# A change to a kernel

A Trainium2 kernel in raw Bass. Each change is traced through the code before it is run; then its result is given, and at the end why.

## The inputs

From the reference program:

~~~python
kernel_name = 'mk_lm_tower_d2_tok_ids256_r4_93718d'
~~~

The reference program's inputs, by name, type and shape:

~~~text
x: int32 [32, 512]
L0_tok_freq_bands: float32 [32]
L0_tok_w1: float32 [64, 128]
L0_tok_b1: float32 [128]
L0_tok_gamma: float32 [128]
L0_tok_beta: float32 [128]
L0_tok_w2: float32 [128, 64]
L0_tok_b2: float32 [64]
L0_attn_w_qkv: float32 [64, 192]
L0_attn_b_qkv: float32 [192]
L0_attn_w_proj: float32 [64, 64]
L0_attn_b_proj: float32 [64]
L0_ffn_router_w: float32 [8, 64]
L0_ffn_w1: float32 [8, 64, 64]
L0_ffn_b1: float32 [8, 64]
L0_ffn_w2: float32 [8, 64, 64]
L0_ffn_b2: float32 [8, 64]
L1_attn_Wqkv: float32 [64, 192]
L1_attn_bqkv: float32 [192]
L1_ffn_Wr: float32 [64, 8]
L1_ffn_br: float32 [8]
L1_ffn_W1: float32 [8, 64, 64]
L1_ffn_b1: float32 [8, 64]
L1_ffn_g1: float32 [8, 64]
L1_ffn_be1: float32 [8, 64]
L1_ffn_m1: float32 [8, 64]
L1_ffn_v1: float32 [8, 64]
L1_ffn_W2: float32 [8, 64, 64]
L1_ffn_b2: float32 [8, 64]
L1_ffn_g2: float32 [8, 64]
L1_ffn_be2: float32 [8, 64]
L1_ffn_m2: float32 [8, 64]
L1_ffn_v2: float32 [8, 64]
L1_ffn_Wo: float32 [8, 64, 64]
L1_ffn_bo: float32 [8, 64]
~~~

## The kernel

This version passes the check below. Parts that the changes do not touch are left out, as marked.

~~~python
from contextlib import ExitStack
import math
import numpy as np
import concourse.bass as bass
from concourse import mybir
F32 = mybir.dt.float32
F32R = mybir.dt.float32r
BF16 = mybir.dt.bfloat16
I32 = mybir.dt.int32
ALU = mybir.AluOpType
ACT = mybir.ActivationFunctionType
AX = mybir.AxisListType.X
NB, T, D = 32, 512, 64
NP = NB // 2
NQ = NB // 4
HID = 2 * D
NF = D // 2
NE = 8
EP = NE // 2
NH, DH = 8, 8
HL = NH // 2
ROUTES = 32
W_OUT, W_TURNED = 18, 17
KW, DIL = 31, 2
TG = T // DIL
QT = 32
NT = TG // QT
# ... lines 28 to 46 left out
def constants():
# ... lines 48 to 74 left out
    for kind, tile in enumerate((0, 1, 2, NT - 1)):
        for r in range(QT):
            first = min(max(tile * QT + r - KW // 2, 0), TG - KW) - window_start(tile)
# ... lines 78 to 87 left out
    for slot in range(2):
# ... lines 89 to 94 left out
def allocate(nc, ctx):
    s = Buffers()
    def sb(name, shape, dt=F32):
        return ctx.enter_context(nc.sbuf_tensor(name, shape, dt))
    s.const = sb("const", [128, CONST_COLS])
# ... lines 100 to 125 left out
    at = 0
# ... lines 127 to 136 left out
    s.n_sq, s.n_var, s.n_ln, s.n_rstd, s.n_z, s.n_zero, *s.n_hop = [ctx.enter_context(nc.semaphore("n_s_" + x)) for x in (
# ... lines 138 to 155 left out
def const(s, name, rows=128):
    at, n = CONST_AT[name]
    return s.const[0:rows, at:at + n]
def col(s, name, k=0):
    return s.cols[:, COLS[name] + k:COLS[name] + k + 1]
# ... lines 161 to 165 left out
def later_loads(s, a):
    experts = lambda t, e: t.rearrange("p (e d) -> p e d", e=e)
    loads = []
    for e2 in range(2):
# ... lines 170 to 187 left out
        for m, first in enumerate((2 * D, D)):
# ... lines 189 to 194 left out
        for slot in range(2):
# ... lines 196 to 198 left out
        first = (2 * D, D)[e2]
# ... lines 200 to 202 left out
def prepare(nc, s, a):
    with ExitStack() as ctx:
        def sb(name, shape, dt=F32):
            return ctx.enter_context(nc.sbuf_tensor(name, shape, dt))
        def sem(name):
            return ctx.enter_context(nc.semaphore(name))
# ... lines 209 to 221 left out
        bias = sb("bias", [HID, NB])
# ... lines 223 to 225 left out
        ps = [ctx.enter_context(nc.psum_tensor(f"prep_ps{n}", [128, 512], F32)) for n in range(8)]
# ... lines 227 to 231 left out
        w1 = a["L0_tok_w1"]
# ... lines 233 to 374 left out
def nth(stage, pair):
    return NP * stage + pair + 1
def quad(stage, n):
    return NP // 4 * stage + n + 1
LAST = NP // 4 - 1
def square(nc, s, p):
    return nc.gpsimd.tensor_tensor(s.sq[p % 8][:], row(s.h, p), row(s.h, p), ALU.mult)
def variance(nc, s, n, bank, start=True, stop=True):
    at = CONST_AT["others"][0] + 6 - 2 * n
    for j in range(4):
        mm = nc.tensor.matmul(bank[32 * j:32 * j + 32, :], s.const[:, at:at + 32], s.sq[4 * (n % 2) + j][:], start=start, stop=stop, skip_group_check=True)
    return mm
# ... lines 387 to 399 left out
def done(n):
    return n + (1 + CREDITS)
def give_credits(eng, *semaphores):
    for sem in semaphores:
        eng.sem_inc(sem, CREDITS)
def row(t, n):
    return t[:, bass.ds(n, 1), :].rearrange("p a b -> p (a b)")
class Step:
    def __init__(self, turn, offset, unroll):
        self.turn, self.offset, self.unroll = turn, offset, unroll
        self.n = turn * unroll + offset
        self.k = offset % unroll
    def of(self, size):
        return self.turn * (self.unroll // size) + self.offset // size
# ... lines 414 to 416 left out
        for lead, stage in stages:
# ... lines 418 to 426 left out
        for lead, stage in stages:
            if k + lead < last * unroll:
                stage(Step(turns, k + lead, unroll))
def unrolled(count, unroll, *stages):
    most = max(lead for lead, _ in stages)
    for n in range(-most, count):
        for lead, stage in stages:
            if 0 <= n + lead < count:
                stage(Step((n + lead) // unroll, (n + lead) % unroll, unroll))
# ... lines 436 to 453 left out
def token_features(nc, s, a, windows):
    with ExitStack() as ctx:
        def sb(name, shape, n=2, dt=F32):
            return [ctx.enter_context(nc.sbuf_tensor(f"tf_{name}{k}", shape, dt)) for k in range(n)]
        def ps(name, shape, n):
            return [ctx.enter_context(nc.psum_tensor(f"tf_{name}{k}", shape, F32)) for k in range(n)]
        def sem(name):
            return ctx.enter_context(nc.semaphore("tf_" + name))
# ... lines 462 to 474 left out
        s_m, s_moved, s_z, s_g = [sem(x) for x in ("m", "moved", "z", "s_g")]
# ... lines 476 to 520 left out
        def _(te):
# ... lines 522 to 545 left out
            def hidden(q):
                te.wait_ge(s_moved, use["spread", q] + 1)
                if q >= 1:
                    te.wait_ge(s_g, 2 * q)
                for j in range(4):
                    r = slice(32 * j, 32 * j + 32)
                    nc.tensor.matmul(p_z[j // 2][:, j % 2, :], s.w1s[r, :], feat[q][r, :], start=True, stop=False, skip_group_check=True)
                for j in range(4):
                    r = slice(32 * j, 32 * j + 32)
                    mm = nc.tensor.matmul(p_z[j // 2][:, j % 2, :], bias_rows[r, q, :], rstd[r, :], start=False, stop=True, skip_group_check=True)
                    if j % 2 == 1:
                        mm.then_inc(s_z, 1)
# ... lines 558 to 593 left out
        def _(sc):
# ... lines 595 to 613 left out
            nc.scalar.activation(s.rstd[:, 0, :], p_var[:], ACT.Ln, bias=s.eps[:]).then_inc(s.n_ln, 1)
# ... lines 615 to 617 left out
        def _(ve):
            v = nc.vector
            def features(q):
                ve.wait_ge(s_part, q + 1)
                v.scalar_tensor_tensor(out=feat[q], in0=const(s, "sin"), scalar=s.phase[:, 1, q:q + 1], in1=part[q % 2],
                                       op0=ALU.mult, op1=ALU.add).then_inc(s_feat, 1)
            def products(q):
# ... lines 625 to 628 left out
                v.scalar_tensor_tensor(out=prod[q % 2], in0=q_bank(q), scalar=s.cross[:, q:q + 1], in1=feat[q],
                                       op0=ALU.add, op1=ALU.mult).then_inc(s_prod, 1)
# ... lines 631 to 634 left out
            v.tensor_reduce(offset[:], squared[:], AX, ALU.add).then_inc(s_offset, 1)
            ve.wait_ge(s_offset, 2)
            v.tensor_scalar(offset[:], offset[:], 1.0 / HID, LN_EPS, ALU.mult, ALU.add).then_inc(s_offset, 1)
# ... lines 638 to 642 left out
            v.tensor_copy(col(s, "tok_b2"), p_m[2][:, 0:1]).then_inc(s_fetched, 1)
# ... lines 644 to 652 left out
            def tokens(p):
                what = ("out", p)
                ve.wait_ge(s_m, use[what] + 1)
                v.tensor_scalar(row(s.h, p), bank(what)[:], col(s, "tok_b2"), None, ALU.add).then_inc(s_moved, 1)
            def turn(step):
# ... lines 658 to 677 left out
            kept = const(s, "kept")
            ve.wait_ge(s_x, 2)
            v.tensor_scalar(s.w_in[:], p_z[0][:, 0, :], kept, None, ALU.mult).then_inc(s_fetched, 1)
            ve.wait_ge(s_x, 3)
            v.tensor_copy(col(s, "a0_bp"), p_z[1][:, 1, 128:129]).then_inc(s_fetched, 1)
            v.tensor_scalar(s.a1_wvk.rearrange("p m d -> p (m d)"), p_z[1][:, 1, 0:128], kept, None, ALU.mult).then_inc(s_fetched, 1)
            turn_rows(nc, s.a1_bvk[:, 0:1, :], const(s, "reflect"), tmp[:, 0:1, :], total[:, W_TURNED + 1:W_TURNED + 2], s_turned, 2 * TURNED)
            ve.wait_ge(s_x, 4)
            v.tensor_scalar(s.moe_w1[:].rearrange("p e d -> p (e d)"), p_z[0][:, 1, :], kept, None, ALU.mult).then_inc(s_fetched, 1)
            ve.wait_ge(s_x, 5)
            v.tensor_scalar(s.f1_w1[:].rearrange("p e d -> p (e d)"), p_z[1][:, 0, :], kept, None, ALU.mult).then_inc(s_fetched, 1)
def window_buffers(nc, ctx):
    return [ctx.enter_context(nc.sbuf_tensor(f"na_v{k}", [128, 2 * NT, 2, HL, 18], F32)) for k in range(2)]
def neighbourhood_attention(nc, s, v):
    with ExitStack() as ctx:
        def sb(name, shape, dt=F32, n=2):
            return [ctx.enter_context(nc.sbuf_tensor(f"na_{name}{k}", shape, dt)) for k in range(n)]
        def ps(name, shape, n=1):
            return [ctx.enter_context(nc.psum_tensor(f"na_{name}{k}", shape, F32)) for k in range(n)]
        def sem(name):
            return ctx.enter_context(nc.semaphore("na_" + name))
# ... lines 699 to 713 left out
        def _(pool):
# ... lines 715 to 728 left out
            def after(at):
                p = at.n
                pool.wait_ge(s_h, done(p))
                if p >= 8:
                    pool.wait_ge(s.n_var, quad(1, p // 4 - 2))
                square(nc, s, p).then_inc(s.n_sq, 1)
# ... lines 735 to 754 left out
        def _(sp):
            sp.wait_ge(s.n_hop[0], hop_done(0, 0))
            for p in range(NP):
                if p >= 4:
                    sp.wait_ge(s.n_z, nth(0, p - 4))
                spread(sp, s, 0, p, 0)
            for n in range(NP // 4):
                sp.wait_ge(s.n_rstd, quad(1, n))
                hop(sp, s, 1, n)
                if n < NP // 4 - 1:
                    sp.wait_ge(s.n_hop[n], hop_done(1, n))
                    for p in range(4 * n, 4 * n + 4):
                        sp.wait_ge(s.n_z, nth(1, p - 4))
                        spread(sp, s, 1, p, n)
        @block.tensor
        def _(te):
            give_credits(te, s_q, s_k, s_v, s_score, s_et, s_o, s_ot, s_out)
            def keys(at):
                if at.k == 0:
                    j = at.of(2)
                    te.wait_ge(s.n_z, nth(0, j))
                    te.wait_ge(s_vd, done(2 * j - 2))
                    te.wait_ge(s_otd, done(j - 3))
                    nc.tensor.matmul(p_m[:], s.a0_wqk[:, 1, :], row(s.z, j), start=True, stop=True).then_inc(s_k, 1)
            def queries(at):
                if at.k == 1:
# ... lines 781 to 783 left out
                    nc.tensor.matmul(p_m[:], s.a0_wqk[:, 0, :], row(s.z, j), start=True, stop=True).then_inc(s_q, 1)
# ... lines 785 to 790 left out
            def window_values(at):
# ... lines 792 to 802 left out
                for t in range(NT):
                    first = par + DIL * window_start(t)
# ... lines 805 to 809 left out
            def turn(at):
# ... lines 811 to 820 left out
            def project(at):
# ... lines 822 to 827 left out
            def scores(at):
# ... lines 829 to 846 left out
            def transposes(b):
                def stage(at):
                    te.wait_ge(s_e, done(2 * at.n + b))
                    te.wait_ge(s_etd, done(2 * at.n + b - 1))
                    for c in range(GROUPS // 2):
                        mm = nc.tensor.transpose(p_t[:, c, :], e[b][:, 2 * c:2 * c + 2, :].rearrange("p h w -> p (h w)"), const(s, "ident"))
                    mm.then_inc(s_et, 1)
                return stage
            def values(b):
                def stage(at):
                    j, par = at.of(2), at.k
                    te.wait_ge(s_etd, done(2 * at.n + b))
                    te.wait_ge(s_on, done(at.n - 1))
                    if b == 0:
                        te.wait_ge(s_vd, done(at.n))
                    for f in range(2):
                        for half in range(2):
                            for c2 in range(2):
                                hp = 2 * f + c2
                                at_col = ((half * 2 + b) * HL + hp) * 18
                                for t in range(4):
                                    mm = nc.tensor.matmul(p_o[QT * t:QT * t + QT, at_col:at_col + 18],
                                                          et[b][:, (f * 2 + half) * 2 + c2, QT * t:QT * t + QT],
                                                          v[j % 2][:, par * NT + 4 * half + t, b, hp, :], start=True, stop=True, skip_group_check=True)
                    mm.then_inc(s_o, 1)
                return stage
            def spreads(at):
                if at.n % 8 == 7:
                    n = at.n // 8
                    te.wait_ge(s.n_sq, nth(1, 4 * n + 3))
                    te.wait_ge(s_otd, done(min(4 * n + 4, NP - 1)))
                    variance(nc, s, n, p_m).then_inc(s.n_var, 1)
# ... lines 879 to 882 left out
        def _(sc):
# ... lines 884 to 889 left out
            def fetch_queries(at):
                if at.k == 1:
# ... lines 892 to 894 left out
                    nc.scalar.activation(q[j % 2][:], p_m[:].rearrange("p (t two) -> p two t", two=2), ACT.Identity, bias=col(s, "a0_bq")).then_inc(s_qd, 1)
            def fetch_keys(at):
                if at.k == 0:
# ... lines 898 to 900 left out
                    nc.scalar.activation(kk[j % 2][:], p_m[:].rearrange("p (t two) -> p two t", two=2), ACT.Identity, bias=col(s, "a0_bk")).then_inc(s_kd, 1)
# ... lines 902 to 916 left out
            def exponential(b):
                def stage(at):
                    sc.wait_ge(s_diff, done(2 * at.n + b))
                    nc.scalar.activation(e[b], e[b], ACT.Exp, scale=float(DH) ** -0.5).then_inc(s_e, 1)
                return stage
            def fetch(b):
                def stage(at):
                    sc.wait_ge(s_et, done(2 * at.n + b))
                    sc.wait_ge(s_o, done(2 * (at.n - 1) + b))
                    nc.scalar.activation(et[b][:], p_t[:], ACT.Copy).then_inc(s_etd, 1)
                return stage
            def fetch_output(at):
                if at.k == 1:
# ... lines 930 to 932 left out
                    nc.scalar.activation(ot[j % 2].rearrange("p a b -> p (a b)"), p_m[:], ACT.Copy).then_inc(s_otd, 1)
            def deviations(at):
                if at.n % 8 == 7:
                    n = at.n // 8
                    sc.wait_ge(s.n_var, quad(1, n))
                    sc.wait_ge(s.n_z, nth(0, NP - 1))
                    nc.scalar.activation(s.rstd[:, n, :], p_m[:], ACT.Ln, bias=s.eps[:]).then_inc(s.n_ln, 1)
                    sc.wait_ge(s.n_ln, 2 + n)
                    nc.scalar.activation(s.rstd[:, n, :], s.rstd[:, n, :], ACT.Exp, scale=-0.5).then_inc(s.n_rstd, 1)
            unrolled(TURNS, 2, (4, fetch_even_values), (6, fetch_queries), (3, fetch(1)), (4, exponential(0)),
                     (6, fetch_keys), (4, fetch_odd_values), (4, exponential(1)), (4, fetch(0)), (2, fetch_output), (0, deviations))
        @block.vector
        def _(ve):
            give_credits(ve, s_max, s_diff, s_rden, s_on, s_h)
            def maximum(b):
                def stage(at):
                    ve.wait_ge(s_score, done(at.n))
                    scored = p_s[b][:].rearrange("p f a (h w) -> p (f a h) w", w=WIN)
                    nc.vector.tensor_reduce(rowmax[b][:], scored, AX, ALU.max).then_inc(s_max, 1)
                    ve.wait_ge(s_max, done(2 * at.n + b))
                    ve.wait_ge(s_et, done(2 * (at.n - 1) + b))
                    nc.vector.tensor_tensor(e[b], scored, rowmax[b][:].unsqueeze(2).broadcast_to([128, GROUPS, WIN]), ALU.subtract).then_inc(s_diff, 1)
                return stage
# ... lines 956 to 965 left out
            def residual(at):
                if at.k == 1:
                    j = at.of(2)
                    ve.wait_ge(s_out, done(j))
                    h = row(s.h, j).rearrange("p (t two) -> p two t", two=2)
                    nc.vector.scalar_tensor_tensor(out=h, in0=p_m[:].rearrange("p (two t) -> p two t", two=2), scalar=col(s, "a0_bp"),
                                                   in1=h, op0=ALU.add, op1=ALU.add).then_inc(s_h, 1)
            unrolled(TURNS, 2, (4, maximum(0)), (4, maximum(1)), (3, normalise), (1, residual))
def fetch_swapped(sp, s, p):
    half = [slice(0, 64), slice(64, 128)]
    for x in range(2):
        sp.dma_start(s.swapped[p % 2][half[x], :], row(s.z, p)[half[1 - x], :]).then_inc(s.n_swapped[p % 2], 16)
def mixture_of_experts(nc, s):
    with ExitStack() as ctx:
        def sb(name, shape, dt=F32, n=2):
            return [ctx.enter_context(nc.sbuf_tensor(f"me_{name}{k}", shape, dt)) for k in range(n)]
        def ps(name, shape, n=1):
            return [ctx.enter_context(nc.psum_tensor(f"me_{name}{k}", shape, F32)) for k in range(n)]
        PAIRS = 4
        groups = PAIRS * 4 * 2
        logits_t = sb("logits_t", [128, T], n=1)[0]
        logits, best, masked, picked, weights = [sb(x, [128, groups, NE], n=1)[0] for x in ("logits", "best", "masked", "picked", "weights")]
        high, middle = [sb(x, [128, groups, NE], BF16, n=1)[0] for x in ("high", "middle")]
# ... lines 989 to 1009 stand in the diff
        def _(pool):
            nc.gpsimd.memset(ct_in[:], 0.0).then_inc(s_zero, 1)
            give_credits(pool, s_hz)
            def rescale(stage, p):
                pool.wait_ge(s.n_bc[p % 4], spread_done(stage, p))
                scaled(nc.gpsimd, s, p).then_inc(s.n_z, 1)
            def after(at):
                p = at.n
                if p < 4:
                    rescale(1, 4 * LAST + p)
# ... lines 1020 to 1025 stand in the diff
                pool.wait_ge(s_hz, done(2 * p))
                nc.gpsimd.tensor_tensor(row(s.h, p), row(s.h, p), odd[at.k][:], ALU.add).then_inc(s_hz, 1)
                pool.wait_ge(s_hz, done(2 * p + 1))
# ... lines 1029 to 1034 stand in the diff
            sp.wait_ge(s.n_hop[LAST], hop_done(1, LAST))
            for p in range(4 * LAST, NP):
                sp.wait_ge(s.n_z, nth(1, p - 4))
                spread(sp, s, 1, p, LAST)
            sp.wait_ge(s.n_rstd, quad(2, 1))
            for n in range(2):
                hop(sp, s, 2, n)
            for p in range(8):
                if p % 4 == 0:
                    sp.wait_ge(s.n_hop[p // 4], hop_done(2, p // 4))
                sp.wait_ge(s.n_z, nth(2, p - 4))
                spread(sp, s, 2, p, p // 4)
            for p in range(2):
                sp.wait_ge(s.n_z, nth(2, p))
                fetch_swapped(sp, s, p)
        @block.tensor
        def _(te):
            give_credits(te, s_t, s_w1, s_c, s_w2, s_rl, s_rt)
            def logits_of(at):
                c = at.of(16)
                if at.k == 0:
                    if c == 1:
                        te.wait_ge(s_route, linked_to(0, 1))
                    if c >= 2:
                        te.wait_ge(s_ct, done(2 * (c - 2) + 1))
                    te.wait_ge(s.n_z, nth(1, PAIRS * c + PAIRS - 1))
                    for j in range(PAIRS):
                        mm = nc.tensor.matmul(p_r[32 * j:32 * j + 32, :], s.moe_wr[:, 0:32], row(s.z, PAIRS * c + j), start=True, stop=True, skip_group_check=True)
                    mm.then_inc(s_rl, 1)
                if at.k == 1:
                    te.wait_ge(s_lt, done(c))
                    for tile in range(4):
                        mm = nc.tensor.transpose(p_r[:, tile * 128:tile * 128 + 128], logits_t[:, tile * 128:tile * 128 + 128], const(s, "ident"))
                    mm.then_inc(s_rt, 1)
            def turn(at):
                if at.k % 8 == 0:
                    c, part = at.of(16), at.k // 8
                    te.wait_ge(s_ctin, done(c))
                    if part == 0 and c < LAST:
                        te.wait_ge(s_route, linked_to(c + 1, 1))
                    else:
                        te.wait_ge(s_ct, done(2 * c + part - 1))
                    if part == 1 and c > 0:
                        te.wait_ge(s_copied, done(c - 1))
                    for t in range(4):
                        mm = nc.tensor.transpose(p_r[:, t * 128:t * 128 + 128], ct_in[:, t, part, :, :, :].rearrange("p b j n -> p (b j n)"), const(s, "ident"))
                    mm.then_inc(s_t, 1)
            def first(at):
                slot, ep = where(at)
                te.wait_ge(s_g, done(2 * at.n - 2))
                if ep == 0:
                    te.wait_ge(s.n_z, nth(1, at.of(4)))
                for b in range(2):
                    for e2 in range(2):
                        mm = nc.tensor.matmul(hidden(at.n, b)[half[e2], :], s.moe_w1[half[b], 2 * ep + e2, :], row(s.z, at.of(4))[half[b], :],
                                              start=True, stop=True, skip_group_check=True)
                mm.then_inc(s_w1, 1)
            def expand(at):
# ... lines 1093 to 1099 stand in the diff
                        mm = nc.tensor.matmul(p_c[half[e2], b, :], s.pick[half[b], slot, ep, half[e2]], routes[half[b], :],
                                              start=True, stop=True, skip_group_check=True)
                mm.then_inc(s_c, 1)
            def second(at):
                slot, ep = where(at)
                routes = ct[at.of(8) % 2]
# ... lines 1106 to 1111 stand in the diff
                for e2 in range(2):
                    for b in range(2):
                        mm = nc.tensor.matmul(p_y[half[b], e2, :], s.moe_w2[half[e2], ep, :], gw[at.k % 2][half[e2], b, :],
                                              start=(ep == 0 and b != e2), stop=(ep == EP - 1), skip_group_check=True)
                mm.then_inc(s_w2, 1)
            def spreads(at):
                if at.n % 16 == 1 and at.n > 16:
                    n = at.n // 16 - 1
# ... lines 1120 to 1130 stand in the diff
                    sc.wait_ge(s_rl, done(c))
                    sc.wait_ge(s_rt, done(c - 1))
                    nc.scalar.activation(logits_t[:], p_r[:], ACT.Copy).then_inc(s_lt, 1)
                if at.k == 9:
                    sc.wait_ge(s_gap, done(c))
                    nc.scalar.activation(gap[:], gap[:], ACT.Tanh, scale=0.5).then_inc(s_tanh, 1)
# ... lines 1137 to 1145 stand in the diff
                    i = at.of(4)
                    sc.wait_ge(s_w2, done(at.n))
                    sc.wait_ge(s_hz, done(2 * (i - 2) + 1))
                    nc.scalar.activation(odd[slot][:], p_y[:, 1, :], ACT.Copy).then_inc(s_odd, 1)
            def fetch(at):
# ... lines 1151 to 1157 stand in the diff
                    n = at.n // 16 - 1
                    sc.wait_ge(s.n_var, quad(2, n))
                    sc.wait_ge(s.n_z, nth(1, 4 * n + 3))
                    nc.scalar.activation(s.rstd[:, n, :], p_r[:], ACT.Copy).then_inc(s_copied, 1)
                    if n == 1:
                        sc.wait_ge(s_copied, done(n))
                        sc.wait_ge(s.n_z, nth(1, NP - 1))
# ... lines 1165 to 1171 stand in the diff
            ve.sem_inc(s_route, LINKS * CREDITS)
            ve.wait_ge(s_zero, 1)
            v = nc.vector
            def wide(x):
                return x[:].unsqueeze(2).broadcast_to([128, groups, NE])
            def router(at):
# ... lines 1178 to 1187 left out
                if at.k == 2:
                    ve.wait_ge(s_rt, done(c))
                    linked(v.tensor_copy(logits[:].rearrange("p (g b) e -> p g (b e)", b=2),
                                         p_r[:].rearrange("p (g n) -> p g n", n=32)[:, :, 0:2 * NE]))
# ... lines 1192 to 1204 left out
                if at.k == 6:
                    link(7)
                    linked(v.scalar_tensor_tensor(out=masked[:], in0=best[:], scalar=-3.0e38, in1=logits[:], op0=ALU.mult, op1=ALU.add))
# ... lines 1208 to 1223 left out
                if at.k == 12:
                    ve.wait_ge(s_tanh, done(c))
                    linked(v.tensor_scalar(w_best[:], gap[:], 0.5, 0.5, ALU.mult, ALU.add))
                    link(14)
                    linked(v.tensor_scalar(w_next[:], gap[:], -0.5, 0.5, ALU.mult, ALU.add))
                    link(15)
                    linked(v.tensor_tensor(best[:], best[:], wide(w_best), ALU.mult))
                if at.k == 13:
# ... lines 1232 to 1234 left out
                    linked(v.tensor_tensor(weights[:], best[:], picked[:], ALU.add))
                if at.k == 14:
# ... lines 1237 to 1239 left out
                    ve.wait_ge(s_t, done(c * 2 - 1))
# ... lines 1241 to 1247 left out
                    for b in range(2):
                        ins = v.tensor_tensor(parts[:, :, b, :, 2 * NE:3 * NE], by_place(weights)[:, :, b], by_place(middle)[:, :, b], ALU.subtract)
                    linked(ins)
                    link(22)
                    ve.sem_inc(s_ctin, 1)
            def weigh(at):
# ... lines 1254 to 1265 stand in the diff
            unrolled(EP * NP, 16, (3, weigh), (2, residual), (AHEAD, router))
CHUNK = 128
CHUNKS = T // CHUNK
def decayed_attention(nc, s):
    with ExitStack() as ctx:
        def sb(name, shape, n=2):
            return [ctx.enter_context(nc.sbuf_tensor(f"da_{name}{k}", shape, F32)) for k in range(n)]
        def ps(name, shape):
            return ctx.enter_context(nc.psum_tensor("da_" + name, shape, F32))
# ... lines 1275 to 1279 left out
        p_qk, p_v, p_s, p_w, p_y = ps("pqk", [128, 2, T]), ps("pv", [128, 2, T]), ps("ps", [128, 2, T]), ps("pw", [128, T]), ps("py", [128, T])
        s_zero, s_qk, s_qkd, s_v, s_vd, s_qd, s_s, s_sm, s_w, s_st, s_state, s_y, s_h = [
            ctx.enter_context(nc.semaphore("da_" + x)) for x in ("zero", "qk", "qkd", "v", "vd", "s_qd", "s", "s_sm", "w", "st", "state", "y", "h")]
        block = ctx.enter_context(nc.Block())
# ... lines 1284 to 1287 left out
        def _(sp):
            def fetch(at):
                if at.n >= 2:
                    sp.wait_ge(s_qk, done(at.n - 2))
                    sp.wait_ge(s.n_z, nth(2, at.n))
                    fetch_swapped(sp, s, at.n)
            def former(at):
                if at.n < 4:
                    for p in (8 + 2 * at.n, 9 + 2 * at.n):
                        if p == 8:
                            sp.wait_ge(s.n_rstd, quad(2, LAST))
                            for n in (2, 3):
                                hop(sp, s, 2, n)
                        if p % 4 == 0:
                            sp.wait_ge(s.n_hop[p // 4], hop_done(2, p // 4))
                        sp.wait_ge(s.n_z, nth(2, p - 4))
                        spread(sp, s, 2, p, p // 4)
            def normal(p):
# ... lines 1306 to 1310 left out
                sp.wait_ge(s.n_z, nth(3, p - 4))
                spread(sp, s, 3, p, n)
            def after(at):
                if at.n >= 5:
                    normal(at.n - 5)
            unrolled(NP, 2, (2, fetch), (0, former), (0, after))
            normal(NP - 5)
            sp.wait_ge(s.n_rstd, quad(3, LAST))
            hop(sp, s, 3, LAST)
# ... lines 1320 to 1325 stand in the diff
                pool.wait_ge(s_y, done(at.n - 2))
                nc.gpsimd.tensor_tensor(qd[at.k][:].rearrange("p (c n) -> p c n", c=CHUNKS - 1),
                                        q[at.k][:, CHUNK:].rearrange("p (c n) -> p c n", c=CHUNKS - 1),
                                        const(s, "chunk_q").unsqueeze(1).broadcast_to([128, CHUNKS - 1, CHUNK]), ALU.mult).then_inc(s_qd, 1)
            def after(at):
                p = at.n
                pool.wait_ge(s_h, done(p))
                if p >= 8:
                    pool.wait_ge(s.n_var, quad(3, p // 4 - 2))
                square(nc, s, p).then_inc(s.n_sq, 1)
# ... lines 1336 to 1340 left out
            def former(at):
                if at.n < 4:
                    for p in (8 + 2 * at.n, 9 + 2 * at.n):
                        pool.wait_ge(s.n_bc[p % 4], spread_done(2, p))
                        scaled(nc.gpsimd, s, p).then_inc(s.n_z, 1)
            unrolled(NP, 2, (1, decayed_queries), (0, former), (0, after))
            normal(NP - 6)
            normal(NP - 5)
# ... lines 1349 to 1356 stand in the diff
                te.wait_ge(s.n_z, nth(2, at.n))
                te.wait_ge(s_qkd, done(at.n - 1))
                for x in range(2):
                    for b in range(2):
                        z = row(s.z, at.n) if b == x else swapped[k][:]
                        mm = nc.tensor.matmul(p_qk[half[b], x, :], s.a1_wqk[half[x], :], z[half[x], :], start=True, stop=True, skip_group_check=True)
                mm.then_inc(s_qk, 1)
                te.wait_ge(s_vd, done(at.n - 1))
                for c in range(CHUNKS):
                    for b in range(2):
                        mm = nc.tensor.matmul(p_v[:, b, chunk(c)], row(s.z, at.n)[half[b], chunk(c)], s.a1_wvk[half[b], :, :].rearrange("p a b -> p (a b)"),
                                              start=True, stop=True, skip_group_check=True)
                mm.then_inc(s_v, 1)
            def scores(at):
# ... lines 1371 to 1383 left out
            def outputs(at):
# ... lines 1385 to 1387 left out
                if at.n == 0:
                    te.wait_ge(s.n_rstd, quad(2, LAST))
                if at.n >= 5:
                    te.wait_ge(s.n_rstd, quad(3, (at.n - 5) // 4))
                for c in range(CHUNKS):
                    for b in range(2):
                        nc.tensor.matmul(p_y[half[b], chunk(c)], v[k][:, b, c, :], sm[k][:, b, c, :], start=(c == 0), stop=False, skip_group_check=True)
                te.wait_ge(s_st, done(at.n))
                te.wait_ge(s_qd, done(at.n))
                for c in range(1, CHUNKS):
                    mm = nc.tensor.matmul(p_y[:, chunk(c)], state[:, c - 1, :], qd[k][:, chunk(c - 1)], start=False, stop=(c == CHUNKS - 1), skip_group_check=True)
                mm.then_inc(s_y, 1)
            def spreads(n, last):
                te.wait_ge(s_h, done(last))
                te.wait_ge(s.n_sq, nth(3, 4 * n + 3))
                variance(nc, s, n, p_y).then_inc(s.n_var, 1)
# ... lines 1404 to 1410 stand in the diff
            sc.preload_act_table_set("natural_log_exp_and_others")
            give_credits(sc, s_qkd)
            def former():
                sc.wait_ge(s.n_var, quad(2, LAST))
                nc.scalar.activation(s.rstd[:, 2, :], s.rstd[:, 2, :], ACT.Ln, bias=s.eps[:])
                nc.scalar.activation(s.rstd[:, LAST, :], p_y[:], ACT.Ln, bias=s.eps[:]).then_inc(s.n_ln, 1)
                sc.wait_ge(s.n_ln, 7)
                nc.scalar.activation(s.rstd[:, 2:4, :], s.rstd[:, 2:4, :], ACT.Exp, scale=-0.5).then_inc(s.n_rstd, 2)
            def fetch(at):
                k = at.k
                sc.wait_ge(s_qk, done(at.n))
                sc.wait_ge(s_s, done(at.n - 2))
                sc.wait_ge(s_qd, done(at.n - 2))
                nc.scalar.activation(q[k][:], p_qk[:, 0, :], ACT.Identity, bias=col(s, "a1_bq"))
                nc.scalar.activation(kk[k][:], p_qk[:, 1, :], ACT.Identity, bias=col(s, "a1_bk")).then_inc(s_qkd, 1)
            def deviations(n):
                sc.wait_ge(s.n_var, quad(3, n))
                sc.wait_ge(s.n_z, nth(2, NP - 1))
                nc.scalar.activation(s.rstd[:, n, :], p_y[:], ACT.Ln, bias=s.eps[:]).then_inc(s.n_ln, 1)
                sc.wait_ge(s.n_ln, 8 + n)
                nc.scalar.activation(s.rstd[:, n, :], s.rstd[:, n, :], ACT.Exp, scale=-0.5).then_inc(s.n_rstd, 1)
            def after(at):
                if at.n >= 5 and at.n % 4 == 1:
                    deviations((at.n - 5) // 4)
            former()
            unrolled(NP, 2, (1, fetch), (0, after))
            deviations(NP // 4 - 1)
        @block.vector
        def _(ve):
            give_credits(ve, s_vd, s_sm, s_st, s_h)
            ve.sem_inc(s_state, 2 * CREDITS)
            def values(at):
                k = at.k
                ve.wait_ge(s_v, done(at.n))
                ve.wait_ge(s_y, done(at.n - 2))
                fetched = p_v[:].rearrange("p b (c m d) -> p m (b c) d", c=CHUNKS, m=2)
                bias = [s.a1_bvk[:, m, :].unsqueeze(1).broadcast_to([128, 2 * CHUNKS, D]) for m in range(2)]
                nc.vector.tensor_tensor(v[k][:].rearrange("p b c d -> p (b c) d"), fetched[:, 0], bias[0], ALU.add)
                nc.vector.scalar_tensor_tensor(out=kd[k][:].rearrange("p b c d -> p (b c) d"), in0=fetched[:, 1], scalar=const(s, "chunk_k"), in1=bias[1],
                                               op0=ALU.mult, op1=ALU.add).then_inc(s_vd, 1)
# ... lines 1451 to 1456 left out
            def states(at):
# ... lines 1458 to 1462 left out
                for j in range(1, CHUNKS - 1):
                    ve.wait_ge(s_state, 2 * at.n + (2 * CREDITS + j))
                    for b in range(2):
                        ins = nc.vector.scalar_tensor_tensor(out=state[half[b], j, half[b]], in0=state[half[b], j - 1, half[b]], scalar=float(np.float32(ALPHA)) ** CHUNK,
                                                             in1=p_w[half[b], D * j:D * j + D], op0=ALU.mult, op1=ALU.add)
                    ins.then_inc(s_state if j < CHUNKS - 2 else s_st, 1)
            def residual(at):
                ve.wait_ge(s_y, done(at.n))
                nc.vector.tensor_tensor(row(s.h, at.n), p_y[:], row(s.h, at.n), ALU.add).then_inc(s_h, 1)
            ve.wait_ge(s_zero, 1)
            unrolled(NP, 2, (0, decay), (0, states), (1, values), (0, residual))
def soft_router(nc, s):
    with ExitStack() as ctx:
        def sb(name, shape):
            return ctx.enter_context(nc.sbuf_tensor("sr_" + name, shape, F32))
# ... lines 1478 to 1480 left out
        ps = [ctx.enter_context(nc.psum_tensor(f"sr_p{k}", [128, 4, 128], F32)) for k in range(6)]
        p_sums = ctx.enter_context(nc.psum_tensor("sr_psums", [128, T], F32))
        p_scale = ctx.enter_context(nc.psum_tensor("sr_pscale", [128, T], F32))
        s_p, s_v, s_a, s_z, s_scale = [ctx.enter_context(nc.semaphore("sr_" + x)) for x in ("pe", "dve", "act", "z", "scale")]
# ... lines 1485 to 1487 left out
        def _(sp):
            sp.wait_ge(s.n_hop[LAST], hop_done(3, LAST))
            for p in ENDS:
                sp.wait_ge(s.n_z, nth(3, p - 4))
# ... lines 1492 to 1498 left out
        def _(te):
# ... lines 1500 to 1514 left out
            for ep in range(EP):
                te.wait_ge(s_a, ep + 3)
                nc.tensor.matmul(ps[5][:].rearrange("p a b -> p (a b)"), s.f1_wdup[:, ep, :, :].rearrange("p a b -> p (a b)"), s.f1_w[:, ep, :],
                                 start=(ep == 0), stop=(ep == EP - 1)).then_inc(s_p, 1)
        @block.scalar
        def _(sc):
            sc.preload_act_table_set("natural_log_exp_and_others")
            sc.wait_ge(s_p, 1)
            nc.scalar.activation(sums[:], p_sums[:], ACT.Copy).then_inc(s_a, 1)
            sc.wait_ge(s_v, 3)
            nc.scalar.activation(w[:], logits[:], ACT.Exp).then_inc(s_a, 1)
            for ep in range(EP):
                sc.wait_ge(s_p, 5 + 4 * (ep + 1))
                nc.scalar.activation(s.f1_w[:, ep, :], ps[1 + ep][:].rearrange("p a b -> p (a b)"), ACT.Copy).then_inc(s_a, 1)
            sc.wait_ge(s_p, 25)
            nc.scalar.activation(s.f1_r, ps[5][:].rearrange("p a b -> p (a b)"), ACT.Copy).then_inc(s_a, 1)
        @block.vector
        def _(ve):
# ... lines 1533 to 1541 left out
            w2 = s.f1_w2[:].rearrange("p a b -> p (a b)")
# ... lines 1543 to 1555 left out
def soft_experts(nc, s, out):
    with ExitStack() as ctx:
        def sb(name, shape, n=2):
            return [ctx.enter_context(nc.sbuf_tensor(f"se_{name}{k}", shape, F32)) for k in range(n)]
        def ps(name, shape, n=1):
            return [ctx.enter_context(nc.psum_tensor(f"se_{name}{k}", shape, F32)) for k in range(n)]
        swapped = sb("zswap", [128, T])
        a1, a2 = sb("a1", [128, 2, T]), sb("a2", [128, 2, T])
        odd, res, rows = sb("odd", [128, T]), sb("res", [128, T]), sb("rows", [128, 2, 4, D])
        total, along, first_of = [sb(x, [128, 4, 2]) for x in ("total", "along", "first")]
        p_1, p_2, p_y, p_t = ps("p1", [128, T], 3), ps("p2", [128, 2, T])[0], ps("py", [128, 2, T])[0], ps("pt", [128, T])[0]
        s_w1, s_a1, s_w2, s_a2, s_wo, s_shifted, s_even, s_odd, s_res, s_t, s_rows, *s_zin = [
            ctx.enter_context(nc.semaphore("se_" + x)) for x in (
                "w1", "s_a1", "w2", "s_a2", "wo", "shifted", "s_even", "s_odd", "s_res", "t", "s_rows", "zin0", "zin1")]
        s_total, s_along, s_first = [ctx.enter_context(nc.semaphore("se_" + x)) for x in ("s_total", "s_along", "s_first")]
        s_out = [ctx.enter_context(nc.semaphore(f"se_out{k}")) for k in range(2)]
# ... lines 1572 to 1574 left out
        def hidden(n, e2):
            return p_1[(2 * n + e2) % 3]
        half = [slice(0, 64), slice(64, 128)]
        @block.gpsimd
        def _(pool):
            for p in range(NP):
                nc.gpsimd.tensor_tensor(row(s.h, p), row(s.h, p), s.f1_r, ALU.add).then_inc(s_shifted, 1)
        @block.tensor
        def _(te):
            give_credits(te, s_w1, s_w2, s_wo, s_t)
            def first(at):
                slot, ep = where(at)
                if ep == 0:
                    te.wait_ge(s_zin[slot], at.of(8) * 32 + 32)
# ... lines 1589 to 1594 left out
                mm.then_inc(s_w1, 1)
            def second(at):
# ... lines 1597 to 1603 left out
                mm.then_inc(s_w2, 1)
            def third(at):
                _, ep = where(at)
                te.wait_ge(s_a2, done(at.n))
                if ep == 0:
                    te.wait_ge(s_even, done(at.of(4) - 1))
                    te.wait_ge(s_odd, done(at.of(4) - 1))
# ... lines 1611 to 1615 left out
            def turn(at):
                slot, ep = where(at)
                if ep == EP - 1:
# ... lines 1619 to 1623 left out
                    mm.then_inc(s_t, 1)
            unrolled(EP * NP, 8, (3, first), (2, second), (1, third), (0, turn))
        @block.scalar
        def _(sc):
            give_credits(sc, s_a1, s_odd)
            def relu(at):
                _, ep = where(at)
                sc.wait_ge(s_w1, done(at.n))
                sc.wait_ge(s_w2, done(at.n - 2))
                for e2 in range(2):
                    nc.scalar.activation(a1[at.k % 2][:, e2, :], hidden(at.n, e2)[:], ACT.Relu,
                                         scale=col(s, "f1_g1", 2 * ep + e2), bias=col(s, "f1_be1", 2 * ep + e2)).then_inc(s_a1, 1)
            def fetch_odd(at):
                slot, ep = where(at)
                if ep == EP - 1:
                    sc.wait_ge(s_wo, done(at.n))
                    sc.wait_ge(s_res, done(at.of(4) - 2))
                    nc.scalar.activation(odd[slot][:], p_y[:, 1, :], ACT.Copy).then_inc(s_odd, 1)
            unrolled(EP * NP, 8, (0, fetch_odd), (3, relu))
        @block.vector
        def _(ve):
            give_credits(ve, s_a2, s_even, s_res, s_total, s_along, s_first, s_rows)
            def weigh(at):
                _, ep = where(at)
                ve.wait_ge(s_w2, done(at.n))
# ... lines 1649 to 1652 left out
            def residual(at):
                slot, ep = where(at)
                if ep == EP - 1:
# ... lines 1656 to 1658 left out
                    ve.wait_ge(s_t, done(i - 2))
                    nc.vector.tensor_tensor(res[slot][:], p_y[:, 0, :], row(s.h, i), ALU.add).then_inc(s_even, 1)
                    ve.wait_ge(s_even, done(i))
                    ve.wait_ge(s_odd, done(i))
                    nc.vector.tensor_tensor(res[slot][:], res[slot][:], odd[slot][:], ALU.add).then_inc(s_res, 1)
            def turned(i):
                return p_t[:].rearrange("p (t b c) -> p t b c", t=4, b=2)
            def sums(at):
                slot, ep = where(at)
                if ep == EP - 1:
                    i = at.of(4)
                    ve.wait_ge(s_t, done(i))
                    v.tensor_reduce(total[slot][:], turned(i), AX, ALU.add).then_inc(s_total, 1)
                    ve.wait_ge(s_total, done(i))
                    v.scalar_tensor_tensor(out=along[slot][:], in0=turned(i)[:, :, :, 0], scalar=MIRROR_FIRST / MIRROR - 1.0, in1=total[slot][:],
                                           op0=ALU.mult, op1=ALU.add).then_inc(s_along, 1)
                    ve.wait_ge(s_along, done(2 * i))
                    v.tensor_scalar(along[slot][:], along[slot][:], MIRROR * MIRROR, None, ALU.mult).then_inc(s_along, 1)
            def turn_back(at):
                slot, ep = where(at)
                if ep == EP - 1:
                    i = at.of(4)
                    ve.wait_ge(s_along, done(2 * i + 1))
                    ve.wait_ge(s_out[slot], at.of(8) * 16 + 16)
                    v.scalar_tensor_tensor(out=first_of[slot][:], in0=along[slot][:], scalar=-MIRROR_FIRST / MIRROR, in1=turned(i)[:, :, :, 0],
                                           op0=ALU.mult, op1=ALU.add).then_inc(s_first, 1)
                    v.tensor_tensor(rows[slot][:].rearrange("p b t c -> p t b c"), turned(i),
                                    along[slot][:].unsqueeze(3).broadcast_to([128, 4, 2, D]), ALU.subtract).then_inc(s_first, 1)
                    ve.wait_ge(s_first, done(2 * i + 1))
                    v.tensor_copy(rows[slot][:, :, :, 0].rearrange("p b t -> p t b"), first_of[slot][:]).then_inc(s_rows, 1)
# ... lines 1689 to 1691 left out
        def _(sp):
            for x in s_out:
                sp.sem_inc(x, 16)
            def fetch(at):
                k, z = at.k, row(s.z, at.n)
                sp.wait_ge(s_w1, done(EP * at.n - (EP + 1)))
# ... lines 1698 to 1736 left out
~~~

## The check

Each version is built for the chip and then run in the instruction-level simulator with its race detector on. The run must end, and the outputs must be finite and agree with the reference within bounds. A version can fail by a data race, a semaphore race, a deadlock, NaN or inf, wrong values, a read of memory that it has not written, or a refusal by the build. The simulator fills memory that was never written with NaN and refuses most reads of bytes that still belong to an earlier tile.

## Change 1, to the kernel above

~~~diff
--- before.py
+++ after.py
@@ -989,21 +989,26 @@
         first_of, second_of, top, gap, w_best, w_next = [sb(x, [128, groups], n=1)[0] for x in ("first", "second", "top", "gap", "wbest", "wnext")]
         ct_in = sb("ctin", [128, 4, 2, 2, 2, ROUTES], n=1)[0]
         ct, ct_parts = sb("ct", [128, T]), sb("ct_parts", [128, T], BF16)
-        g = [s.z[:, NP + 2 * n:NP + 2 * n + 2, :] for n in range(4)]
+        AHEAD_G, BEHIND_G, LAST_AHEAD = 9, 4, 42
+        g = [s.z[:, NP + 2 * n:NP + 2 * n + 2, :] for n in range(7)]
         gw, even, odd = sb("gw", [128, 2, T]), sb("even", [128, T]), sb("odd", [128, T])
         p_1, p_c, p_y, p_r = ps("p1", [128, T], 3), ps("pc", [128, 2, T])[0], ps("py", [128, 2, T])[0], ps("pr", [128, T])[0]
         s_rl, s_lt, s_rt, s_route, s_gap, s_tanh, s_ctin, s_copied = [ctx.enter_context(nc.semaphore("me_" + x)) for x in (
             "rl", "lt", "rt", "route", "gap", "tanh", "s_ctin", "copied")]
         LINKS = 21
         AHEAD = 24
-        s_zero, s_hz, s_t, s_ct, s_w1, s_c, s_g, s_gw, s_w2, s_even, s_odd = [
-            ctx.enter_context(nc.semaphore("me_" + x)) for x in ("zero", "hz", "t", "ct", "w1", "c", "g", "gw", "w2", "s_even", "s_odd")]
+        s_zero, s_hz, s_t, s_ct, s_parts, s_w1, s_c, s_g, s_gw, s_w2, s_even, s_odd = [
+            ctx.enter_context(nc.semaphore("me_" + x)) for x in ("zero", "hz", "t", "ct", "s_parts", "w1", "c", "g", "gw", "w2", "s_even", "s_odd")]
         block = ctx.enter_context(nc.Block())
         half = [slice(0, 64), slice(64, 128)]
         def where(at):
             return at.k // EP % 2, at.k % EP
         def hidden(n, b):
             return p_1[(2 * n + b) % 3]
+        def while_ahead(stage):
+            return lambda at: stage(at) if at.n <= LAST_AHEAD else None
+        def when_behind(stage):
+            return lambda at: stage(at) if at.n > LAST_AHEAD else None
         def linked_to(c, m):
             return LINKS * c + LINKS * CREDITS + m
         @block.gpsimd
@@ -1020,6 +1025,8 @@
                 if 10 <= p < 14:
                     rescale(2, 2 * (p - 10))
                     rescale(2, 2 * (p - 10) + 1)
+                if p == NP - 1:
+                    return
                 pool.wait_ge(s_even, done(p))
                 nc.gpsimd.tensor_tensor(row(s.h, p), row(s.h, p), even[at.k][:], ALU.add).then_inc(s_hz, 1)
                 pool.wait_ge(s_odd, done(p))
@@ -1029,6 +1036,10 @@
                 if p >= 8:
                     pool.wait_ge(s.n_var, quad(2, p // 4 - 2))
                 square(nc, s, p).then_inc(s.n_sq, 1)
+                if p == NP - 2:
+                    nc.gpsimd.tensor_scalar(even[1][:], row(s.z, NP - 1), const(s, "kept"), None, ALU.mult).then_inc(s_hz, 1)
+                    pool.wait_ge(s_hz, done(2 * p + 2))
+                    nc.gpsimd.tensor_tensor(row(s.h, NP - 1), row(s.h, NP - 1), even[1][:], ALU.add).then_inc(s_hz, 1)
             unrolled(NP, 2, (0, after))
         @block.sync
         def _(sp):
@@ -1093,7 +1104,7 @@
                 slot, ep = where(at)
                 routes = ct_parts[at.of(8) % 2]
                 if at.k % 8 == 0:
-                    te.wait_ge(s_ct, done(at.of(8)))
+                    te.wait_ge(s_parts, done(at.of(8)))
                 te.wait_ge(s_gw, done(at.n - 1))
                 for b in range(2):
                     for e2 in range(2):
@@ -1106,6 +1117,7 @@
                 if ep == 0:
                     te.wait_ge(s_even, done(at.of(4) - 1))
                     te.wait_ge(s_odd, done(at.of(4) - 1))
+                    te.wait_ge(s_ct, done(at.of(8)))
                     for b in range(2):
                         nc.tensor.matmul(p_y[half[b], b, :], s.moe_b2[half[b], slot, :], routes[half[b], :], start=True, stop=False, skip_group_check=True)
                 te.wait_ge(s_gw, done(at.n))
@@ -1120,11 +1132,11 @@
                     te.wait_ge(s.n_sq, nth(2, 4 * n + 3))
                     te.wait_ge(s_ct, done(2 * n + 2))
                     variance(nc, s, n, p_r).then_inc(s.n_var, 1)
-            unrolled(EP * NP, 16, (4, turn), (6, first), (3, expand), (2, second), (AHEAD, logits_of), (0, spreads))
+            unrolled(EP * NP, 16, (4, turn), (AHEAD_G, while_ahead(first)), (BEHIND_G, when_behind(first)), (3, expand), (2, second), (AHEAD, logits_of), (0, spreads))
         @block.scalar
         def _(sc):
             sc.preload_act_table_set("gelu_and_others")
-            give_credits(sc, s_ct, s_g, s_lt, s_tanh, s_copied, s_odd)
+            give_credits(sc, s_ct, s_parts, s_g, s_lt, s_tanh, s_copied, s_odd)
             def router(at):
                 c = at.of(16)
                 if at.k == 0:
@@ -1137,9 +1149,9 @@
             def gelu(at):
                 _, ep = where(at)
                 sc.wait_ge(s_w1, done(at.n))
-                sc.wait_ge(s_gw, done(at.n - 4))
+                sc.wait_ge(s_gw, done(at.n - 7))
                 for b in range(2):
-                    nc.scalar.activation(g[at.n % 4][:, b, :], hidden(at.n, b)[:], ACT.Gelu, bias=col(s, "moe_b1", ep)).then_inc(s_g, 1)
+                    nc.scalar.activation(g[at.n % 7][:, b, :], hidden(at.n, b)[:], ACT.Gelu, bias=col(s, "moe_b1", ep)).then_inc(s_g, 1)
             def fetch_odd(at):
                 slot, ep = where(at)
                 if ep == EP - 1:
@@ -1151,7 +1163,9 @@
                 if at.k % 8 == 0:
                     sc.wait_ge(s_t, done(at.of(8)))
                     sc.wait_ge(s_w2, done(at.n - 13))
-                    nc.scalar.activation(ct_parts[at.of(8) % 2][:], p_r[:], ACT.Copy)
+                    nc.scalar.activation(ct_parts[at.of(8) % 2][:], p_r[:], ACT.Copy).then_inc(s_parts, 1)
+            def fetch_whole(at):
+                if at.k % 8 == 0:
                     nc.scalar.activation(ct[at.of(8) % 2][:], p_r[:], ACT.Copy).then_inc(s_ct, 1)
             def deviations(at):
                 if at.n % 16 == 1 and at.n > 16:
@@ -1165,7 +1179,7 @@
                         nc.scalar.activation(s.rstd[:, 0:2, :], s.rstd[:, 0:2, :], ACT.Ln, bias=s.eps[:]).then_inc(s.n_ln, 1)
                         sc.wait_ge(s.n_ln, 6)
                         nc.scalar.activation(s.rstd[:, 0:2, :], s.rstd[:, 0:2, :], ACT.Exp, scale=-0.5).then_inc(s.n_rstd, 2)
-            unrolled(EP * NP, 16, (2, fetch_odd), (4, fetch), (6, gelu), (AHEAD, router), (0, deviations))
+            unrolled(EP * NP, 16, (4, fetch), (AHEAD_G, while_ahead(gelu)), (BEHIND_G, when_behind(gelu)), (2, fetch_odd), (4, fetch_whole), (AHEAD, router), (0, deviations))
         @block.vector
         def _(ve):
             give_credits(ve, s_gw, s_even, s_gap, s_ctin)
@@ -1254,12 +1268,19 @@
                 ve.wait_ge(s_g, done(2 * at.n + 1))
                 ve.wait_ge(s_c, done(at.n))
                 ve.wait_ge(s_w2, done(at.n - 2))
-                nc.vector.tensor_tensor(gw[at.k % 2][:], p_c[:], g[at.n % 4], ALU.mult).then_inc(s_gw, 1)
+                nc.vector.tensor_tensor(gw[at.k % 2][:], p_c[:], g[at.n % 7], ALU.mult).then_inc(s_gw, 1)
             def residual(at):
                 slot, ep = where(at)
                 if ep == EP - 1:
                     i = at.of(4)
                     ve.wait_ge(s_w2, done(at.n))
+                    if i == NP - 1:
+                        ve.wait_ge(s_hz, done(2 * i + 1))
+                        nc.vector.tensor_tensor(row(s.h, i), p_y[:, 0, :], row(s.h, i), ALU.add).then_inc(s_even, 1)
+                        ve.wait_ge(s_even, done(i))
+                        ve.wait_ge(s_odd, done(i))
+                        nc.vector.tensor_tensor(row(s.h, i), row(s.h, i), odd[slot][:], ALU.add)
+                        return
                     ve.wait_ge(s_hz, done(2 * (i - 2) + 1))
                     nc.vector.scalar_tensor_tensor(out=even[slot][:], in0=row(s.z, i), scalar=const(s, "kept"), in1=p_y[:, 0, :],
                                                    op0=ALU.mult, op1=ALU.add).then_inc(s_even, 1)
@@ -1320,6 +1341,7 @@
         @block.gpsimd
         def _(pool):
             nc.gpsimd.memset(state[:], 0.0).then_inc(s_zero, 1)
+            square(nc, s, NP - 1).then_inc(s.n_sq, 1)
             give_credits(pool, s_qd)
             def decayed_queries(at):
                 pool.wait_ge(s_qkd, done(at.n))
@@ -1349,8 +1371,6 @@
         @block.tensor
         def _(te):
             give_credits(te, s_qk, s_v, s_s, s_w, s_y)
-            te.wait_ge(s.n_sq, nth(2, NP - 1))
-            variance(nc, s, LAST, p_y).then_inc(s.n_var, 1)
             def project(at):
                 k = at.k
                 te.wait_ge(s.n_swapped[k], at.of(2) * 32 + 32)
@@ -1404,7 +1424,11 @@
             def after(at):
                 if at.n >= 5 and at.n % 4 == 1:
                     spreads((at.n - 5) // 4, at.n - 1)
-            unrolled(NP, 2, (0, scores), (1, project), (0, after), (0, outputs))
+            def former(at):
+                if at.n == 0:
+                    te.wait_ge(s.n_sq, nth(2, NP - 1))
+                    variance(nc, s, LAST, p_y).then_inc(s.n_var, 1)
+            unrolled(NP, 2, (0, scores), (1, project), (0, former), (0, after), (0, outputs))
             spreads(NP // 4 - 1, NP - 1)
         @block.scalar
         def _(sc):
~~~

### Trace

1. Hunks in order.
 - h1: `g` grows from 4 to 7 slots of `s.z` (rows NP..NP+13); new `s_parts`; lead constants 9, 4, 42; two filter wrappers.
 - h2, h3 (Pool): `after(15)` returns early; `after(14)` also computes `even[1]` from z row 15 and adds it to h row 15, giving two `s_hz` increments.
 - h4, h5 (PE): `expand` waits on `s_parts`; `second` waits on `s_ct` at ep 0.
 - h6 (PE): `first` is split between leads 9 and 4.
 - h7 to h10 (ACT): credits for `s_parts`; ring of 7; `fetch` split into parts and whole; stage order changed.
 - h11 (DVE): ring of 7; own path for pair 15.
 - h12: Pool of `decayed_attention` squares pair 15 after its memset.
 - h13, h14: PE's wait on `s.n_sq` and `variance(nc, s, LAST, p_y)` move from the top of the block into a stage `former` of `unrolled`.

2. Ring rows. Slot 6 is `s.z[:, 28:30, :]`. The allocation of `s.z` is among lines 100 to 125, left out, so its row count cannot be read. The earlier ring reached row 23. This stays open and carries no verdict.

3. Ring reuse. `gelu(n)` writes slot n % 7 after `sc.wait_ge(s_gw, done(at.n - 7))`, and `weigh(n-7)` is the reader of that slot. That wait closes the overwrite. `weigh(n)` reads after `ve.wait_ge(s_g, done(2 * at.n + 1))`.

4. Filters. The lead-9 stage runs step i+9 while it is at most 42, so its last trip is i = 33. The lead-4 stage starts with step 43 at i = 39 and ends with step 63 at i = 59. Each of 64 steps runs once, in order, on both PE and ACT, so the counts of `s_w1` and `s_g` hold.

5. Does lead 9 lock PE? At iteration i, `first(i+9)` waits for `s_g` done(2i+16), the first half of `gelu(i+8)`. That needs `weigh(i+1)`, which needs `expand(i+1)` (PE iteration i-2) and `s_w2` of i-1 (PE iteration i-3). Both are issued earlier on PE. On ACT, `gelu(i+8)` stands in iteration i-1, after `fetch_odd(i)` of iteration i-2, which needs `second(i)` of PE iteration i-2. No cycle appears here.

6. `p_r` with the split fetch. Group j: `fetch` increments `s_parts`, `fetch_whole` increments `s_ct` later in the same ACT iteration. Next writers of `p_r` wait on `s_ct`: `turn` part 1 waits for done(2c), `turn` part 0 at c = LAST for done(2c-1), `spreads` for done(2n+2), `logits_of` for done(2(c-2)+1). So PE does not overwrite the bank under the second copy. `expand(8j)` waits done(j) on `s_parts`, at PE iteration 8j-3, after ACT's iteration 8j-4. `second` reads `ct` only after `te.wait_ge(s_ct, done(at.of(8)))`.

7. Overwriting of `ct` slots: `ct[j % 2]` was read by `second` at steps 8j-16 and 8j-12. ACT holds `s_t` of group j, whose transposes PE issues at iteration 8j-4, after `second(8j-3)`. The Trainium skill's TensorE page states that matmuls complete in program order, so the readers are finished.

8. Pair 15 in the mixture. Pool at p = 14 spends indices 28 and 29, then 30 on `even[1]`, with `pool.wait_ge(s_hz, done(2 * p + 2))` = done(30), then 31 on h row 15. DVE waits done(31), then adds `p_y[:, 0, :]`, waits done(15) on `s_even` and `s_odd`, and adds `odd[1]`. `even[1]` was last read by Pool at p = 13, followed by its wait done(26). z row 15 was written at p = 3 and is covered through the logits of c = 3 and the chain to `s_even`. The sum is unchanged: h + kept·z + even + odd. Operands are SBUF for Pool; DVE takes one PSUM input. The final DVE add carries no increment; its order against the next block rests on the block's end.

9. `square(15)` in the next block writes `sq[7]`. Its reader, the variance of n = 1, was waited for at p = 12 to 14 by quad(2, 1). The `s.n_sq` count reaches nth(2, 15) = 48 as before, without Pool waiting on anything else.

10. The moved variance: who waits for it? ACT in `decayed_attention` calls `former()` before its `unrolled`. Its first line is `sc.wait_ge(s.n_var, quad(2, LAST))`, the value 4·2+3+1 = 12. The mixture's `spreads` runs at n = 17, 33 and 49, taking the count to 11. The twelfth increment can only come from PE's `variance(nc, s, LAST, p_y)` here.

11. PE by hand with `(0, scores), (1, project), (0, former), (0, after), (0, outputs)`. Iteration -1: only `project(0)`, whose wait `s_qkd` done(-1) = CREDITS is met by the credits, since `give_credits(sc, s_qkd)` precedes ACT's `former()`. Iteration 0: `scores(0)` (waits left out), then `project(1)`, then `former(0)`.

12. `project(1)` has `te.wait_ge(s_qkd, done(at.n - 1))` = done(0) = CREDITS + 1. The one real increment is the last activation of ACT's `fetch(0)`. On ACT, `fetch(0)` belongs to iteration -1 of `unrolled(NP, 2, (1, fetch), (0, after))`, behind `former()`.

13. Closing the loop: PE stands at `project(1)`, or already at `scores(0)`, waiting for `fetch(0)`; ACT stands at `former()` waiting for n_var 12; n_var 12 is issued by PE after `project(1)`. Could another engine break it? Pool's `decayed_queries(0)` waits on `s_qkd` too, and no other engine increments `s_qkd` or `s.n_var`. Before the change, the variance came first on PE, ahead of `project`, so ACT was released. The cycle is independent of timing.

14. Weighing. The mixture's reordering holds on the printed lines; the row count of `s.z` stays unseen. The cycle between PE's `project(1)` and ACT's `former()` is certain on every schedule, and no printed fault is met earlier. The run is expected to stop in `decayed_attention` with PE and ACT waiting on each other.

Verdict before the run: it deadlocks (chance of passing: 3 in 100).

### Result

The version deadlocked.

~~~text
DeadlockException: Deadlock detected!
simulate(): machine quiescent with 7 timeline(s) still parked — deadlock:
  Core 0: ACT waits for PE, PE waits for ACT.
  Core 0: ACT is stuck at I-11085 (Activation, kernel.py:1439): n_s_var (Sem103) is 11 and must be >= 12. PE I-10309 (Matmult, kernel.py:385) would add 1, but comes 32 instructions after I-10272, where PE is stuck; 4 more instructions would add to it.
  Core 0: PE is stuck at I-10272 (EventSemaphore, just before kernel.py:1396): da_qkd (Sem187) is 16 and must be >= 17. ACT I-11093 (Activation, kernel.py:1449) would add 1, but comes 6 instructions after I-11085, where ACT is stuck; 15 more instructions would add to it.
  Core 0: DVE is stuck at I-11202 (EventSemaphore, just before kernel.py:1479): da_s (Sem191) is 16 and must be >= 17. PE I-10280 (Matmult, kernel.py:1396) would add 1, but comes 8 instructions after I-10272, where PE is stuck; 15 more instructions would add to it.
  Core 0: PL is stuck at I-10121 (EventSemaphore, just before kernel.py:1349): da_qkd (Sem187) is 16 and must be >= 17. ACT I-11093 (Activation, kernel.py:1449) would add 1, but comes 6 instructions after I-11085, where ACT is stuck; 15 more instructions would add to it.
  Core 0: SP is stuck at I-9988 (DMACopy, kernel.py:388): n_s_rstd (Sem105) is 10 and must be >= 12. ACT I-11088 (Activation, kernel.py:1442) would add 2, but comes 3 instructions after I-11085, where ACT is stuck; 4 more instructions would add to it.
~~~

## Trying a fix

Steps 11 to 13 found it: ACT in `former()` has `n_s_var` at 11 of 12, while PE in `project(1)` has `da_qkd` at 16 of 17. The twelfth increment must precede `project(1)`; running stage `former` first in iteration 0 still leaves `project(0)` ahead of the variance.

~~~diff
--- before.py
+++ after.py
@@ -1429,5 +1429,5 @@
                     te.wait_ge(s.n_sq, nth(2, NP - 1))
                     variance(nc, s, LAST, p_y).then_inc(s.n_var, 1)
-            unrolled(NP, 2, (0, scores), (1, project), (0, former), (0, after), (0, outputs))
+            unrolled(NP, 2, (0, former), (0, scores), (1, project), (0, after), (0, outputs))
             spreads(NP // 4 - 1, NP - 1)
         @block.scalar
~~~

PE now issues `project(0)`, then the variance, whose only wait is on Pool's early `square(nc, s, NP - 1)`. ACT can pass 12, run `fetch(0)` and release both `scores(0)` and `project(1)`. `outputs(0)` still waits for `quad(2, LAST)` before it writes `p_y`, and no count changes. The remaining risk is a race hidden by the stop, chiefly around the last DVE add to `h` row 15 without an increment; block order likely covers it. Chance of passing: 90 in 100.

The patched version passed the check.

The run confirms the reordering, and with it row 15's last add in the simulator; no chip ran it. The patch cures the cycle. It no longer puts `scores(0)` and `project(1)` ahead of the variance; `project(0)` stays ahead. "PE in `project(1)`" is false: kernel.py:1396 lies past `project`, in `scores(0)`. "must precede `project(1)`" is too strong: moving ACT's `fetch(0)` ahead of `former()` also breaks the cycle.

## Why change 1 failed

A wait stops everything behind it on its engine, as the code and the message show. PE parks in `scores(0)`, before it reaches `project(1)`. Before the change, the variance at the top of PE's block came ahead of all of PE's waits on `s_qkd`. The Trainium skill's page on hangs names an unsatisfiable set of semaphore waits as a cause, so a chip would hang too (not run).

The trace in hindsight. The verdict before the run was right. Steps 10, 12 and 13 decided it. Step 14's "The cycle between PE's `project(1)` and ACT's `former()`" does not name the place where PE stops: PE stops earlier, in `scores(0)`, since I-10272 stands just before the matmuls at kernel.py:1396, the last of which adds to `da_s`. Step 13 had left this open with "or already at `scores(0)`", because the waits of `scores` are left out. Step 1 is false in its labels from "h7 to h10 (ACT)" on: the diff has 13 hunks, hunks 7 to 9 are ACT's (its credits stand in hunk 6), and the labels "h11" to "h13, h14" are each one too high.

Step 2 rested on left-out lines. Its doubt about the rows of `s.z` is settled, as far as the check goes, by the patched version, which leaves the ring of 7 alone. Step 8's final add, left to the block's end, is settled the same way.

To carry over. When a block of work that raises a semaphore is moved later on one engine, list the engines that wait for it and check whether what they issue behind that wait is needed, directly or through other engines, by the work now standing in front of it.
